# Synchronisation around the shared PSUM tensor psV in the Mamba input pass

A Trainium2 kernel in raw Bass, reviewed for correctness before it was run.

## The reference

~~~python
import numpy as np
import jax
import jax.numpy as jnp
def _softmax(x, axis=-1):
    return jax.nn.softmax(x, axis=axis)
def _gelu(x):
    return jax.nn.gelu(x, approximate=True)
def _silu(x):
    return jax.nn.silu(x)
def _sigmoid(x):
    return jax.nn.sigmoid(x)
def _layernorm(x, axis=-1, eps=1e-05):
    m = jnp.mean(x, axis=axis, keepdims=True)
    v = jnp.var(x, axis=axis, keepdims=True)
    return (x - m) / jnp.sqrt(v + eps)
def _scatter_add(tgt, idx, src, axis=0):
    return tgt.at[idx].add(src)
def _segment_sum(src, seg, n):
    return jax.ops.segment_sum(src, seg, n)
kernel_name = 'mk_flamingo_gated_d1_seqx_r2_793fd1'
def setup_inputs(seed: int=0):
    np.random.seed(seed)
    _w = jnp.asarray
    def _rec_inputs():
        import jax
        import jax.numpy as jnp
        _rk = jax.random.key(seed)
        x = 4.136e-05 + 0.9999 * jax.random.normal(jax.random.fold_in(_rk, 1), (4, 1024, 1024), jnp.float32)
        _lenS = 1024 - jax.random.randint(jax.random.fold_in(_rk, 7), (4,), 0, max(1, 1024 // 4) + 1, jnp.int32)
        _lenS2 = 1024 - jax.random.randint(jax.random.fold_in(_rk, 8), (4,), 0, max(1, 1024 // 4) + 1, jnp.int32)
        _ctx_1024P = jax.random.normal(jax.random.fold_in(_rk, 11), (4, 16, 512), jnp.float32)
        _ctx_1024c = jax.random.dirichlet(jax.random.fold_in(_rk, 511), 0.3 * jnp.ones((16,), jnp.float32), (4, 1024))
        _ctx_1024t = jnp.einsum('bsk,bkd->bsd', _ctx_1024c, _ctx_1024P)
        _ctx_1024t = _ctx_1024t * jax.lax.rsqrt(jnp.mean(jnp.square(_ctx_1024t)) + 1e-12) * 0.953939
        ctx_1024 = -0.000292821 + 1.00034 * (_ctx_1024t + 0.3 * jax.random.normal(jax.random.fold_in(_rk, 611), (4, 1024, 512), jnp.float32))
        _g = jax.random.normal(jax.random.fold_in(_rk, 9001), (2, 1), jnp.float32)
        _g = jnp.sign(_g) * jnp.maximum(jnp.abs(_g), 1.0) + (_g == 0) * 1.0
        g_xattn = _g[0]
        g_ffn = _g[1]
        return (x, ctx_1024, g_xattn, g_ffn)
    x, ctx_1024, g_xattn, g_ffn = _rec_inputs()
    def _L0_xattn_setup():
        import jax, jax.numpy as jnp
        import numpy as np
        import math
        B, L, DM = (2, 1024, 512)
        DS, DC, EXP = (16, 4, 2)
        DI = EXP * DM
        DR = math.ceil(DM / 16)
        DT_MIN, DT_MAX, DT_FLOOR = (0.001, 0.1, 0.0001)
        def _ssm_forward(hidden_states, z, in_proj_w, conv_w, conv_b, x_proj_w, dt_proj_w, dt_proj_b, A_log, D):
            b = hidden_states.shape[0]
            x = jnp.einsum('ed,bld->bel', in_proj_w, hidden_states)
            xp = jnp.pad(x, ((0, 0), (0, 0), (DC - 1, 0)))
            xc = jax.lax.conv_general_dilated(xp, conv_w[:, None, :], window_strides=(1,), padding='VALID', dimension_numbers=('NCH', 'OIH', 'NCH'), feature_group_count=DI)
            u = jax.nn.silu(xc + conv_b[None, :, None])
            x_dbl = jnp.einsum('ke,bel->bkl', x_proj_w, u)
            dt_lo = x_dbl[:, :DR]
            Bm = x_dbl[:, DR:DR + DS]
            Cm = x_dbl[:, DR + DS:]
            delta = jax.nn.softplus(jnp.einsum('er,brl->bel', dt_proj_w, dt_lo) + dt_proj_b[None, :, None])
            A = -jnp.exp(A_log)
            def step(state, xs):
                d_t, B_t, C_t, u_t = xs
                dA = jnp.exp(d_t[..., None] * A)
                state = state * dA + (d_t * u_t)[..., None] * B_t[:, None, :]
                y_t = jnp.einsum('ben,bn->be', state, C_t)
                return (state, y_t)
            xs = (jnp.moveaxis(delta, -1, 0), jnp.moveaxis(Bm, -1, 0), jnp.moveaxis(Cm, -1, 0), jnp.moveaxis(u, -1, 0))
            state0 = jnp.zeros((b, DI, DS), delta.dtype)
            _, ys = jax.lax.scan(step, state0, xs)
            y = jnp.moveaxis(ys, 0, -1)
            y = y + D[None, :, None] * u
            y = y * jax.nn.silu(z)
            return jnp.swapaxes(y, 1, 2)
        key = jax.random.key(seed)
        ks = jax.random.split(key, 8)
        hidden_states = jax.random.normal(ks[0], (B, L, DM), jnp.float32)
        z = jax.random.normal(ks[1], (B, DI, L), jnp.float32)
        in_proj_w = jax.random.normal(ks[2], (DI, DM), jnp.float32) * DM ** (-0.5)
        conv_w = jax.random.normal(ks[3], (DI, DC), jnp.float32) * DC ** (-0.5)
        conv_b = jnp.zeros((DI,), jnp.float32)
        x_proj_w = jax.random.normal(ks[4], (DR + 2 * DS, DI), jnp.float32) * DI ** (-0.5)
        dt_std = DR ** (-0.5)
        dt_proj_w = jax.random.uniform(ks[5], (DI, DR), jnp.float32, -dt_std, dt_std)
        dt = jnp.exp(jax.random.uniform(ks[6], (DI,), jnp.float32) * (math.log(DT_MAX) - math.log(DT_MIN)) + math.log(DT_MIN))
        dt = jnp.clip(dt, DT_FLOOR)
        dt_proj_b = dt + jnp.log(-jnp.expm1(-dt))
        A_log = jnp.log(jnp.broadcast_to(jnp.arange(1, DS + 1, dtype=jnp.float32), (DI, DS)))
        D = jnp.ones((DI,), jnp.float32)
        return dict(hidden_states=hidden_states, z=z, in_proj_w=in_proj_w, conv_w=conv_w, conv_b=conv_b, x_proj_w=x_proj_w, dt_proj_w=dt_proj_w, dt_proj_b=dt_proj_b, A_log=A_log, D=D)
    _L0_xattn_all = _L0_xattn_setup()
    _L0_xattn_in = {k: v for k, v in _L0_xattn_all.items() if k in ('in_proj_w', 'conv_w', 'conv_b', 'x_proj_w', 'dt_proj_w', 'dt_proj_b', 'A_log', 'D')}
    del _L0_xattn_all
    def _L0_ffn_setup():
        import jax, jax.numpy as jnp
        import numpy as np
        E = 32
        K = 4
        G = 4
        TG = 2
        H = 1024
        F = 512
        FS = 1024
        SCALE = 2.0
        B, S = (2, 512)
        N = B * S
        CAP = 2 * (N * K // E)
        def _gate(x, gate_w, gate_bias):
            logits = x @ gate_w.T
            scores = jax.nn.sigmoid(logits)
            sc = scores + gate_bias
            n = x.shape[0]
            grp = sc.reshape(n, G, E // G)
            group_scores = jax.lax.top_k(grp, 2)[0].sum(-1)
            _, gidx = jax.lax.top_k(group_scores, TG)
            gmask = jnp.zeros((n, G), sc.dtype).at[jnp.arange(n)[:, None], gidx].set(1.0)
            smask = jnp.repeat(gmask, E // G, axis=1)
            tmp = jnp.where(smask > 0, sc, 0.0)
            _, topk_idx = jax.lax.top_k(tmp, K)
            topk_w = jnp.take_along_axis(scores, topk_idx, axis=1)
            topk_w = topk_w / (topk_w.sum(-1, keepdims=True) + 1e-20)
            return (topk_idx, topk_w * SCALE)
        def _moe(x, topk_idx, topk_w, w1, w2, w3):
            n = x.shape[0]
            flat_e = topk_idx.reshape(-1)
            oh = jax.nn.one_hot(flat_e, E, dtype=jnp.int32)
            pos = (jnp.cumsum(oh, axis=0) * oh).sum(-1) - 1
            keep = pos < CAP
            slot = jnp.where(keep, pos, CAP)
            x_rep = jnp.repeat(x, K, axis=0)
            buf = jnp.zeros((E, CAP, H), x.dtype).at[flat_e, slot].set(x_rep, mode='drop')
            h = jax.nn.silu(jnp.einsum('ech,ehf->ecf', buf, w1)) * jnp.einsum('ech,ehf->ecf', buf, w3)
            ob = jnp.einsum('ecf,efh->ech', h, w2)
            y = ob[flat_e, jnp.minimum(slot, CAP - 1)]
            y = jnp.where(keep[:, None], y, 0.0)
            return (y.reshape(n, K, H) * topk_w[:, :, None]).sum(1)
        key = jax.random.key(seed)
        ks = jax.random.split(key, 9)
        w = 0.02
        return {'hidden_states': jax.random.normal(ks[0], (B, S, H), jnp.float32), 'gate_w': jax.random.normal(ks[1], (E, H), jnp.float32) * w, 'gate_bias': jax.random.normal(ks[2], (E,), jnp.float32) * w, 'w1': jax.random.normal(ks[3], (E, H, F), jnp.float32) * w, 'w2': jax.random.normal(ks[4], (E, F, H), jnp.float32) * w, 'w3': jax.random.normal(ks[5], (E, H, F), jnp.float32) * w, 'shared_gate': jax.random.normal(ks[6], (H, FS), jnp.float32) * w, 'shared_up': jax.random.normal(ks[7], (H, FS), jnp.float32) * w, 'shared_down': jax.random.normal(ks[8], (FS, H), jnp.float32) * w}
    _L0_ffn_all = _L0_ffn_setup()
    _L0_ffn_in = {k: v for k, v in _L0_ffn_all.items() if k in ('gate_w', 'gate_bias', 'w1', 'w2', 'w3', 'shared_gate', 'shared_up', 'shared_down')}
    del _L0_ffn_all
    return {'x': x, 'ctx_1024': ctx_1024, 'g_xattn': g_xattn, 'g_ffn': g_ffn, 'L0_xattn_in_proj_w': _L0_xattn_in['in_proj_w'], 'L0_xattn_conv_w': _L0_xattn_in['conv_w'], 'L0_xattn_conv_b': _L0_xattn_in['conv_b'], 'L0_xattn_x_proj_w': _L0_xattn_in['x_proj_w'], 'L0_xattn_dt_proj_w': _L0_xattn_in['dt_proj_w'], 'L0_xattn_dt_proj_b': _L0_xattn_in['dt_proj_b'], 'L0_xattn_A_log': _L0_xattn_in['A_log'], 'L0_xattn_D': _L0_xattn_in['D'], 'L0_ffn_gate_w': _L0_ffn_in['gate_w'], 'L0_ffn_gate_bias': _L0_ffn_in['gate_bias'], 'L0_ffn_w1': _L0_ffn_in['w1'], 'L0_ffn_w2': _L0_ffn_in['w2'], 'L0_ffn_w3': _L0_ffn_in['w3'], 'L0_ffn_shared_gate': _L0_ffn_in['shared_gate'], 'L0_ffn_shared_up': _L0_ffn_in['shared_up'], 'L0_ffn_shared_down': _L0_ffn_in['shared_down']}
def reference(x, ctx_1024, g_xattn, g_ffn, L0_xattn_in_proj_w, L0_xattn_conv_w, L0_xattn_conv_b, L0_xattn_x_proj_w, L0_xattn_dt_proj_w, L0_xattn_dt_proj_b, L0_xattn_A_log, L0_xattn_D, L0_ffn_gate_w, L0_ffn_gate_bias, L0_ffn_w1, L0_ffn_w2, L0_ffn_w3, L0_ffn_shared_gate, L0_ffn_shared_up, L0_ffn_shared_down):
    import jax
    import jax.numpy as jnp
    def _L0_xattn_ref(hidden_states, z, in_proj_w, conv_w, conv_b, x_proj_w, dt_proj_w, dt_proj_b, A_log, D):
        import jax, jax.numpy as jnp
        import numpy as np
        import math
        B, L, DM = (2, 1024, 512)
        DS, DC, EXP = (16, 4, 2)
        DI = EXP * DM
        DR = math.ceil(DM / 16)
        DT_MIN, DT_MAX, DT_FLOOR = (0.001, 0.1, 0.0001)
        def _ssm_forward(hidden_states, z, in_proj_w, conv_w, conv_b, x_proj_w, dt_proj_w, dt_proj_b, A_log, D):
            b = hidden_states.shape[0]
            x = jnp.einsum('ed,bld->bel', in_proj_w, hidden_states)
            xp = jnp.pad(x, ((0, 0), (0, 0), (DC - 1, 0)))
            xc = jax.lax.conv_general_dilated(xp, conv_w[:, None, :], window_strides=(1,), padding='VALID', dimension_numbers=('NCH', 'OIH', 'NCH'), feature_group_count=DI)
            u = jax.nn.silu(xc + conv_b[None, :, None])
            x_dbl = jnp.einsum('ke,bel->bkl', x_proj_w, u)
            dt_lo = x_dbl[:, :DR]
            Bm = x_dbl[:, DR:DR + DS]
            Cm = x_dbl[:, DR + DS:]
            delta = jax.nn.softplus(jnp.einsum('er,brl->bel', dt_proj_w, dt_lo) + dt_proj_b[None, :, None])
            A = -jnp.exp(A_log)
            def step(state, xs):
                d_t, B_t, C_t, u_t = xs
                dA = jnp.exp(d_t[..., None] * A)
                state = state * dA + (d_t * u_t)[..., None] * B_t[:, None, :]
                y_t = jnp.einsum('ben,bn->be', state, C_t)
                return (state, y_t)
            xs = (jnp.moveaxis(delta, -1, 0), jnp.moveaxis(Bm, -1, 0), jnp.moveaxis(Cm, -1, 0), jnp.moveaxis(u, -1, 0))
            state0 = jnp.zeros((b, DI, DS), delta.dtype)
            _, ys = jax.lax.scan(step, state0, xs)
            y = jnp.moveaxis(ys, 0, -1)
            y = y + D[None, :, None] * u
            y = y * jax.nn.silu(z)
            return jnp.swapaxes(y, 1, 2)
        return _ssm_forward(hidden_states, z, in_proj_w, conv_w, conv_b, x_proj_w, dt_proj_w, dt_proj_b, A_log, D)
    def _L0_ffn_ref(hidden_states, gate_w, gate_bias, w1, w2, w3, shared_gate, shared_up, shared_down):
        import jax, jax.numpy as jnp
        import numpy as np
        E = 32
        K = 4
        G = 4
        TG = 2
        H = 1024
        F = 512
        FS = 1024
        SCALE = 2.0
        B, S = (2, 512)
        N = B * S
        CAP = 2 * (N * K // E)
        def _gate(x, gate_w, gate_bias):
            logits = x @ gate_w.T
            scores = jax.nn.sigmoid(logits)
            sc = scores + gate_bias
            n = x.shape[0]
            grp = sc.reshape(n, G, E // G)
            group_scores = jax.lax.top_k(grp, 2)[0].sum(-1)
            _, gidx = jax.lax.top_k(group_scores, TG)
            gmask = jnp.zeros((n, G), sc.dtype).at[jnp.arange(n)[:, None], gidx].set(1.0)
            smask = jnp.repeat(gmask, E // G, axis=1)
            tmp = jnp.where(smask > 0, sc, 0.0)
            _, topk_idx = jax.lax.top_k(tmp, K)
            topk_w = jnp.take_along_axis(scores, topk_idx, axis=1)
            topk_w = topk_w / (topk_w.sum(-1, keepdims=True) + 1e-20)
            return (topk_idx, topk_w * SCALE)
        def _moe(x, topk_idx, topk_w, w1, w2, w3):
            n = x.shape[0]
            flat_e = topk_idx.reshape(-1)
            oh = jax.nn.one_hot(flat_e, E, dtype=jnp.int32)
            pos = (jnp.cumsum(oh, axis=0) * oh).sum(-1) - 1
            keep = pos < CAP
            slot = jnp.where(keep, pos, CAP)
            x_rep = jnp.repeat(x, K, axis=0)
            buf = jnp.zeros((E, CAP, H), x.dtype).at[flat_e, slot].set(x_rep, mode='drop')
            h = jax.nn.silu(jnp.einsum('ech,ehf->ecf', buf, w1)) * jnp.einsum('ech,ehf->ecf', buf, w3)
            ob = jnp.einsum('ecf,efh->ech', h, w2)
            y = ob[flat_e, jnp.minimum(slot, CAP - 1)]
            y = jnp.where(keep[:, None], y, 0.0)
            return (y.reshape(n, K, H) * topk_w[:, :, None]).sum(1)
        b, s, h = hidden_states.shape
        x = hidden_states.reshape(-1, h)
        topk_idx, topk_w = _gate(x, gate_w, gate_bias)
        out = _moe(x, topk_idx, topk_w, w1, w2, w3)
        shared = jax.nn.silu(x @ shared_gate) * (x @ shared_up) @ shared_down
        return (out + shared).reshape(b, s, h)
    x = x + jnp.tanh(g_xattn[0]) * _L0_xattn_ref(ctx_1024, _layernorm(x, axis=-1), L0_xattn_in_proj_w, L0_xattn_conv_w, L0_xattn_conv_b, L0_xattn_x_proj_w, L0_xattn_dt_proj_w, L0_xattn_dt_proj_b, L0_xattn_A_log, L0_xattn_D)
    x = x + jnp.tanh(g_ffn[0]) * _L0_ffn_ref(_layernorm(x, axis=-1), L0_ffn_gate_w, L0_ffn_gate_bias, L0_ffn_w1, L0_ffn_w2, L0_ffn_w3, L0_ffn_shared_gate, L0_ffn_shared_up, L0_ffn_shared_down)
    return x
_drawn_inputs = setup_inputs
def setup_inputs(seed=0):
    import zlib
    import numpy as np
    out = dict(_drawn_inputs(seed))
    spreads = {'L0_xattn_conv_b': (0.0, 0.1), 'L0_xattn_D': (1.0, 0.2)}
    factors = {'L0_xattn_dt_proj_w': 4.68}
    for name, (base, spread) in spreads.items():
        noise = np.random.default_rng([zlib.crc32(name.encode()), seed]).standard_normal(out[name].shape)
        drawn = base * np.exp(spread * noise) if base else spread * noise
        out[name] = jnp.asarray(drawn.astype(out[name].dtype))
    for name, factor in factors.items():
        out[name] = (out[name] * factor).astype(out[name].dtype)
    return out
~~~

## The kernel before

This version failed with a data race:

~~~text
PsumBankConflict: PSUM bank conflict (core 0): PE WRITE(psV) and the earlier Activation READ(psV) both use PSUM bank 4, partitions 0-31, and nothing orders them: the earlier instruction is Activation instruction #10 and engine PE is only synchronized with Activation instructions through #9. Two engines may not access one 2048-byte PSUM bank within the same 32-partition quadrant at the same time, reads included and whether or not their bytes overlap (here partitions 0-127 on Activation and 0-127 on PE): the bank is one single-ported RAM per partition and the hardware does not arbitrate. On trn2 the NEFF runs to completion and NRT reports TRAINIUM_NC_ERROR_TYPE_PSUM_COLLISION (NRT_EXEC_COMPLETED_WITH_ERR, code 1004), a colliding read can return corrupted data and a colliding Activation or DVE write is mostly dropped; measured for every pairing of a PE write, an Activation read or write and a DVE read or write in one block, clean across quadrants and across banks. Order the two with a semaphore wait, or put them on different banks. (neuron-cc's scheduler fences such pairs, in a pass concourse does not run; Tile serializes the accesses to each PSUM bank.)
Prior Instruction I-2009 : ACT Activation wait:S[p1_gate_transposed]>=1 out=[dt.float32@szT_set:[[1024, 128], [1, 1024]]] in=[dt.float32@psV_set:[[1024, 128], [1, 1024]], 0, 1, 0] func=ActivationFunctionType.Copy  update:S[p1_gate_copied]++1
[cut]
~~~

Parts that the change does not touch are left out, as marked.

~~~python
from contextlib import ExitStack
import concourse.bass as bass
from concourse import mybir
P = 128
B, L, DM = 4, 1024, 512
DI, NST, DR, DC = 1024, 16, 32, 4
H, F, FS = 1024, 512, 1024
NE, TOPK, NG, TG = 32, 4, 4, 2
CAP = 2 * (2 * 512 * TOPK // NE)
NT = B * L
SCALE, EPS = 2.0, 1e-5
ET = DI // P
KD = DM // P
KH = H // P
TT = NT // P
ST = NE * CAP // P
TPE = CAP // P
HB = 512
NEWTON = 3
ROOT = 3 + 3 * NEWTON
CHOICE = 21
ROUTE = CHOICE + 5
DROPPED = 1 << 16
TB = 32
NC = L // TB
GN = 4
ALU = mybir.AluOpType
ACT = mybir.ActivationFunctionType
# ... lines 29 to 32 left out
AX = mybir.AxisListType.X
# ... lines 34 to 47 left out
class Semaphores(list):
# ... lines 49 to 54 left out
    def __call__(self, name):
        self.append(self.nc.alloc_semaphore(name))
# ... lines 57 to 89 left out
def mamba_inputs(nc, io, dr):
    with ExitStack() as ctx:
        sb = lambda name, shape, dt=F32: ctx.enter_context(nc.sbuf_tensor(name, shape, dt))
        sem = Semaphores(nc, ctx)
        Q, SR, ZG = B * ET, 4, 4
        USILU, XP, ZS, SZT, DT, LOG, DUT = 1, 2, ZG, ZG + 1, ET + 2, ET + 4, ET + 6
# ... lines 96 to 117 left out
        stats = sb("stats", [P, 12])
        mv = sb("mv", [P, ZG, 2])
        rstd = sb("rstd", [P, 2, 2, ZG])
        root = sb("root", [P, 2, ZG])
        psX = [ctx.enter_context(nc.psum_tensor(f"psX{i}", [P, L], F32)) for i in range(2)]
        psV = ctx.enter_context(nc.psum_tensor("psV", [P, L], F32))
        psD = ctx.enter_context(nc.psum_tensor("psD", [DR + 2 * NST, L], F32))
        vT = psV[:].rearrange("p (t c) -> p t c", c=P)
        s_w = sem("p1_weights")
        s_first = sem("p1_first_operands")
        s_w2 = sem("p1_in_proj_rest")
        s_ctx = sem("p1_ctx_loaded")
        s_psx = sem("p1_in_projected")
        s_cv = sem("p1_conv_steps")
        s_conv = sem("p1_conv_done")
        s_u = sem("p1_u_ready")
        s_xp = sem("p1_xproj_done")
        s_xd = sem("p1_xd_ready")
        s_xdhi = sem("p1_xd_heads")
        s_xdlo = sem("p1_xd_rests")
        s_wdhi = sem("p1_dt_weight_heads")
        s_wdlo = sem("p1_dt_weight_rests")
        s_relu = sem("p1_relu_done")
        s_cst = sem("p1_c_stored")
        s_dt = sem("p1_step_sizes")
        s_abs = sem("p1_abs_done")
        s_exp = sem("p1_exp_done")
        s_ln = sem("p1_ln_done")
        s_cs = sem("p1_correction_steps")
        s_cor = sem("p1_correction")
        s_lc = sem("p1_log1p")
        s_dl = sem("p1_delta")
        s_du = sem("p1_du")
        s_dutr = sem("p1_du_transposed")
        s_duhi = sem("p1_du_heads")
        s_dulo = sem("p1_du_rests")
        s_dust = [sem(f"p1_du_stored{i}") for i in range(2)]
        s_st = [sem(f"p1_delta_stored{i}") for i in range(SR)]
        s_ust = [sem(f"p1_u_stored{i}") for i in range(2 * ET)]
        s_xs = sem("p1_x_loaded_for_stats")
        s_bn = sem("p1_bn_stats")
        s_fence = sem("p1_dve_gate")
        s_mv = sem("p1_mean_and_variance")
        s_rt = sem("p1_root_steps")
        s_z = sem("p1_z_scales")
        s_xz = [sem(f"p1_xz_loaded{i}") for i in range(2)]
        s_sz = sem("p1_gate")
        s_sztr = sem("p1_gate_transposed")
        s_szev = sem("p1_gate_copied")
        s_szst = sem("p1_gate_stored")
        s_bttr = sem("p1_b_transposed")
        s_bthi = sem("p1_b_heads")
        s_btlo = sem("p1_b_rests")
        s_btst = sem("p1_b_stored")
        s_a = sem("p1_a")
        s_a2 = sem("p1_a2")
        s_ast = sem("p1_a_stored")
        block = ctx.enter_context(nc.Block())
        f32 = lambda ap: ap.bitcast(F32)
        def steps(body):
            for s in range(Q + DUT + 1):
                body(s)
        def on_tile(s, lag, do):
            if 0 <= s - lag < Q:
                do(s - lag)
        def passed(s, lag):
            return min(max(s - lag + 1, 0), Q)
        def batch_at(s, et):
            return s // ET - 1 if s % ET == et and 0 < s // ET <= B else None
        def u_at(q, start=0, size=L):
            return u[:, (q // ET) % 2, q % ET, start:start + size]
        def times_u(eng, q):
            eng.wait_ge(s_dl, q + 1)
            eng.tensor_tensor(ebuf[:, q % SR, :], rbuf[:, q % SR, :], u_at(q), ALU.mult).then_inc(s_du, 1)
        tail = lambda q: q >= Q - LOG
        late = lambda q: q >= Q - ET
        def du_bank(q):
            bank = psX[q % 2] if q + DUT >= Q else psV
            return bank[:].rearrange("p (t c) -> p t c", c=P)
        def b_before(s):
            return min(max((s - 4) // ET, 0), B)
        @block.sync
        def _(sp):
            w_src = io["w_in"].rearrange("(k p) e -> p k e", p=P)
            ctx_src = io["ctxT"].rearrange("b (k p) l -> b p k l", p=P)
            sp.dma_start(w_in[:, :, 0:HB], w_src[:, :, 0:HB]).then_inc(s_first, 16)
            sp.dma_start(ctxT[:, 0, :, 0:HB], ctx_src[0][:, :, 0:HB]).then_inc(s_first, 16)
            for dst, src in ((w_x[:], io["w_x"].rearrange("(t p) k -> p t k", p=P)),
                             *((w_dt[k * DR:(k + 1) * DR], io["w_dt"]) for k in range(P // DR)),
                             (conv_w[:], io["conv_w"].rearrange("(t p) k -> p t k", p=P)),
                             (conv_b[:], io["conv_b"]), (dt_b[:], io["dt_b"]),
                             (a_neg[:], io["a_log_d"].rearrange("(t p) k -> p t k", p=P)), (ident[:], io["ident"])):
                sp.dma_start(dst, src).then_inc(s_w, 16)
            sp.dma_start(ctxT[:, 0, :, HB:L], ctx_src[0][:, :, HB:L]).then_inc(s_ctx, 16)
            sp.dma_start(w_in[:, :, HB:DI], w_src[:, :, HB:DI]).then_inc(s_w2, 16)
            def x_tile(q):
                return io["x"][q // ET, (q % ET) * P:(q % ET + 1) * P, :]
            def load_stats(q):
                after(sp, s_bn, q)
                sp.dma_start(xs[:], x_tile(q)).then_inc(s_xs, 16)
            def load_z(q):
                after(sp, s_sztr, q - 1)
                sp.dma_start(xz[:, q % 2, :], x_tile(q)).then_inc(s_xz[q % 2], 16)
            def load_ctx(b):
                after(sp, s_psx, (b - 1) * ET)
                sp.dma_start(ctxT[:, b % 2], ctx_src[b]).then_inc(s_ctx, 16)
            def store_u(q):
                sp.wait_ge(s_u, q + 1)
                sp.dma_start(dr["u"][q], u_at(q)).then_inc(s_ust[q % (2 * ET)], 16)
            def store_c(b):
                sp.wait_ge(s_xd, b + 1)
                sp.dma_start(dr["c"][b], xd[DR + NST:DR + 2 * NST, :]).then_inc(s_cst, 16)
            def store_b(b):
                sp.wait_ge(s_bthi, b + 1)
                sp.wait_ge(s_btlo, b + 1)
                for c in range(4):
                    sp.dma_start(dr["bT"][b, c].rearrange("(t p) n -> p t n", p=P), f32(bT[:, c % 2])).then_inc(s_btst, 16)
            def store_delta(q):
                sp.wait_ge(s_dl, q + 1)
                sp.dma_start(dr["dl"][q], rbuf[:, q % SR, :]).then_inc(s_st[q % SR], 16)
            def store_gate(q):
                sp.wait_ge(s_szev, q + 1)
                sp.dma_start(dr["szT"][q], szT[:]).then_inc(s_szst, 16)
            def store_du(q):
                for part, ready in ((0, s_duhi), (1, s_dulo)):
                    sp.wait_ge(ready, q + 1)
                    sp.dma_start(dr["duT"][q, part].rearrange("(t p) e -> p t e", p=P), f32(duT[:, part]))\
                        .then_inc(s_dust[part], 16)
            def step(s):
                on_tile(s, 0, load_stats)
                on_tile(s, DUT, store_du)
                if s % ET == 1 and s // ET + 1 < B:
                    load_ctx(s // ET + 1)
                on_tile(s, XP, store_u)
                on_tile(s, LOG + 1, store_delta)
                b = batch_at(s, 3)
                if b is not None:
                    store_c(b)
                b = batch_at(s, 4)
                if b is not None:
                    store_b(b)
                on_tile(s, ZS - 1, load_z)
                on_tile(s, SZT, store_gate)
            steps(step)
            sp.wait_ge(s_a2, 1)
            sp.dma_start(dr["a"].rearrange("t p n -> p t n"), a_neg[:]).then_inc(s_ast, 16)
            sp.wait_ge(s_ast, 16)
            sp.wait_ge(s_cst, 16 * B)
            sp.wait_ge(s_btst, 64 * B)
            for s in s_ust:
                sp.wait_ge(s, 16 * B // 2)
            for s in s_st:
                sp.wait_ge(s, 16 * Q // SR)
            for s in (*s_dust, s_szst):
                sp.wait_ge(s, 16 * Q)
        @block.tensor
        def _(pe):
            pe.wait_ge(s_first, 32)
            def in_proj(q, hb):
                b, et = q // ET, q % ET
                if et == 0 and hb == 0 and b:
                    pe.wait_ge(s_ctx, b * 16 + 16)
                if q == 0 and hb == 1:
                    pe.wait_ge(s_ctx, 16)
                if q == HB // P and hb == 0:
                    pe.wait_ge(s_w2, 16)
                if hb == 0:
                    after(pe, s_conv, q - 1)
                for k in range(KD):
                    mm = pe.matmul(psX[q % 2][:, hb * HB:(hb + 1) * HB], w_in[:, k, et * P:(et + 1) * P],
                                   ctxT[:, b % 2, k, hb * HB:(hb + 1) * HB], start=(k == 0), stop=(k == KD - 1))
                if hb:
                    mm.then_inc(s_psx, 1)
            def dt_proj(q):
                et = q % ET
                if et == 0:
                    pe.wait_ge(s_xdhi, 2 * (q // ET + 1))
                    pe.wait_ge(s_xdlo, 2 * (q // ET + 1))
                if q == 0:
                    pe.wait_ge(s_wdlo, 2)
                after(pe, s_duhi, min(passed(q + DT, DUT), Q - DUT))
                after(pe, s_dulo, min(passed(q + DT, DUT), Q - DUT))
                after(pe, s_szev, passed(q + DT - 1, SZT))
                after(pe, s_abs, q)
                after(pe, s_relu, q - (Q - ET))
                for hb in range(2):
                    mm = pe.matmul(psV[:, hb * HB:(hb + 1) * HB], w_dts[:, et * P:(et + 1) * P],
                                   xds[:, hb * HB:(hb + 1) * HB], start=True, stop=True)
                mm.then_inc(s_dt, 1)
            def x_proj(q):
                pe.wait_ge(s_u, q + 1)
                if q % ET == 0:
                    after(pe, s_xd, q // ET)
                    after(pe, s_xdlo, 2 * (q // ET))
                for hb in range(2):
                    mm = pe.matmul(psD[:, hb * HB:(hb + 1) * HB], w_x[:, q % ET, :], u_at(q, hb * HB, HB),
                                   start=(q % ET == 0), stop=(q % ET == ET - 1))
                mm.then_inc(s_xp, 1)
            def gate_transpose(q):
                pe.wait_ge(s_sz, q + 1)
                after(pe, s_abs, passed(q + SZT, DT))
                after(pe, s_relu, passed(q + SZT, DT) - (Q - ET))
                after(pe, s_bthi, b_before(q + SZT))
                after(pe, s_btlo, b_before(q + SZT))
                for t in range(ET):
                    mm = pe.transpose(vT[:, t, :], xz[:, q % 2, t * P:(t + 1) * P], ident[:])
                mm.then_inc(s_sztr, 1)
            def b_transpose(b):
                pe.wait_ge(s_xd, b + 1)
                after(pe, s_szev, passed((b + 1) * ET + 3, SZT))
                after(pe, s_abs, passed((b + 1) * ET + 3, DT))
                after(pe, s_relu, passed((b + 1) * ET + 3, DT) - (Q - ET))
                for t in range(ET):
                    mm = pe.transpose(vT[:, t, 0:NST], xd[DR:DR + NST, t * P:(t + 1) * P], ident[DR:DR + NST, DR:DR + NST])
                mm.then_inc(s_bttr, 1)
            def du_transpose(q):
                pe.wait_ge(s_du, q + 1)
                if q + DUT < Q:
                    after(pe, s_szev, passed(q + DUT - 1, SZT))
                    after(pe, s_abs, passed(q + DUT - 1, DT))
                    after(pe, s_bthi, b_before(q + DUT))
                    after(pe, s_btlo, b_before(q + DUT))
                else:
                    pe.wait_ge(s_conv, Q)
                    pe.wait_ge(s_duhi, q - 1)
                    pe.wait_ge(s_dulo, q - 1)
                for t in range(ET):
                    mm = pe.transpose(du_bank(q)[:, t, :], ebuf[:, q % SR, t * P:(t + 1) * P], ident[:])
                mm.then_inc(s_dutr, 1)
            def step(s):
                if s == 1:
                    pe.wait_ge(s_w, 16 * 10)
                on_tile(s, DUT, du_transpose)
                on_tile(s, 0, lambda q: in_proj(q, 0))
                on_tile(s, DT, dt_proj)
                on_tile(s, 0, lambda q: in_proj(q, 1))
                on_tile(s, SZT, gate_transpose)
                on_tile(s, XP, x_proj)
                b = batch_at(s, 3)
                if b is not None:
                    b_transpose(b)
            steps(step)
        @block.scalar
        def _(act):
            act.wait_ge(s_w, 16 * 10)
            act.activation(w_dts[:], w_dt, ACT.Copy).then_inc(s_wdhi, 1)
            act.activation(a_neg[:, :, 0:NST], a_neg[:, :, 0:NST], ACT.Exp).then_inc(s_a, 1)
            def low_rank(b):
                act.wait_ge(s_xp, b * ET + ET)
                after(act, s_cst, b * 16)
                after(act, s_bttr, b)
                after(act, s_dt, b * ET)
                for k in range(2):
                    act.activation(xds[k * DR:(k + 1) * DR, :], psD[0:DR, :], ACT.Copy).then_inc(s_xdhi, 1)
                act.activation(xd[:, :], psD[:, :], ACT.Copy).then_inc(s_xd, 1)
            def b_head(b):
                act.wait_ge(s_bttr, b + 1)
                after(act, s_btst, b * 64)
                act.activation(bT[:, 0], vT[:, :, 0:NST], ACT.Copy).then_inc(s_bthi, 1)
            def u_silu(q):
                act.wait_ge(s_conv, q + 1)
                act.activation(u_at(q), u_at(q), ACT.Silu).then_inc(s_u, 1)
            def z_silu(q):
                et, par = q % ZG, (q // ZG) % 2
                act.wait_ge(s_z, q // ZG + 1)
                act.wait_ge(s_xz[q % 2], (q // 2) * 16 + 16)
                act.activation(xz[:, q % 2, :], xz[:, q % 2, :], ACT.Silu, bias=rstd[:, par, 1, et:et + 1],
                               scale=rstd[:, par, 0, et:et + 1]).then_inc(s_sz, 1)
            def gate_copy(q):
                act.wait_ge(s_sztr, q + 1)
                after(act, s_szst, q * 16)
                act.activation(szT[:], vT, ACT.Copy).then_inc(s_szev, 1)
            def du_head(q):
                act.wait_ge(s_dutr, q + 1)
                after(act, s_dust[0], q * 16)
                act.activation(duT[:, 0], du_bank(q), ACT.Copy).then_inc(s_duhi, 1)
            def softplus(q):
                et = q % ET
                act.wait_ge(s_dt, q + 1)
                after(act, s_st[q % SR], (q // SR) * 16)
                after(act, s_dutr, q - SR + 1)
                if not late(q):
                    act.activation(rbuf[:, q % SR, :], psV[:, :], ACT.Relu, bias=dt_b[:, et:et + 1])
                act.activation(ebuf[:, q % SR, :], psV[:, :], ACT.Abs, bias=dt_b[:, et:et + 1]).then_inc(s_abs, 1)
                if q % 2:
                    act.wait_ge(s_abs, q + 1)
                    for e in (q - 1, q):
                        act.activation(ebuf[:, e % SR, :], ebuf[:, e % SR, :], ACT.Exp, scale=-1.0).then_inc(s_exp, 1)
                    act.wait_ge(s_exp, q + 1)
                    after(act, s_dl, q - SR + 1)
                    for e in (q - 1, q):
                        act.activation(lbuf[:, e % SR, :], ebuf[:, e % SR, :], ACT.Ln, bias=1.0).then_inc(s_ln, 1)
            def step(s):
                on_tile(s, DUT, du_head)
                on_tile(s, USILU, u_silu)
                on_tile(s, ZS, z_silu)
                b = batch_at(s, 2)
                if b is not None:
                    low_rank(b)
                on_tile(s, DT, softplus)
                on_tile(s, SZT, gate_copy)
                b = batch_at(s, 3)
                if b is not None:
                    b_head(b)
            steps(step)
        @block.vector
        def _(dve):
            cv = Steps(dve, s_cv, DC - 1)
            cs = Steps(dve, s_cs, 1)
            rt = Steps(dve, s_rt, 3 + 4 * NEWTON)
            def gate_stats(q):
                dve.wait_ge(s_xs, q * 16 + 16)
                after(dve, s_mv, q)
                dve.bn_stats(stats[:, 0:6], xs[:, 0:HB])
                dve.bn_stats(stats[:, 6:12], xs[:, HB:L]).then_inc(s_bn, 1)
                dve.wait_ge(s_bn, q + 1)
                dve.sem_inc(s_fence, 1)
                if q % ZG == 0:
                    after(dve, s_z, q // ZG)
                dve.bn_aggr(mv[:, q % ZG, :], stats[:, :]).then_inc(s_mv, 1)
            def gate_scales(g):
                rt.start(g)
                dve.wait_ge(s_mv, g * ZG + ZG)
                after(dve, s_sz, (g - 1) * ZG)
                inverse_roots(rt, dve, rstd[:, g % 2, 0, :], mv[:, :, 1], root)
                rt.end()
                dve.scalar_tensor_tensor(out=rstd[:, g % 2, 1, :], in0=mv[:, :, 0], scalar=-1.0,
                                         in1=rstd[:, g % 2, 0, :], op0=ALU.mult, op1=ALU.mult).then_inc(s_z, 1)
            def convolve(q):
                et, px = q % ET, psX[q % 2]
                dve.wait_ge(s_psx, q + 1)
                after(dve, s_ust[q % (2 * ET)], (q // (2 * ET)) * 16)
                after(dve, s_du, q - 2 * ET + 1)
                cv.start(q)
                cv.then(dve.tensor_scalar(u_at(q), px[:, :], conv_w[:, et, DC - 1:DC], conv_b[:, et:et + 1],
                                          ALU.mult, ALU.add))
                for k in range(1, DC):
                    ins = dve.scalar_tensor_tensor(out=u_at(q, k, L - k), in0=px[:, 0:L - k],
                                                   scalar=conv_w[:, et, DC - 1 - k:DC - k], in1=u_at(q, k, L - k),
                                                   op0=ALU.mult, op1=ALU.add)
                    if k < DC - 1:
                        cv.then(ins)
                    else:
                        ins.then_inc(s_conv, 1)
                cv.end()
            def correction(q):
                cs.start(q)
                dve.wait_ge(s_exp, q + 1)
                dve.wait_ge(s_ln, q + 1)
                after(dve, s_cor, q)
                cs.then(dve.tensor_scalar(cbuf[:], ebuf[:, q % SR, :], 1.0, 1.0, ALU.add, ALU.subtract))
                dve.tensor_tensor(ebuf[:, q % SR, :], ebuf[:, q % SR, :], cbuf[:], ALU.subtract).then_inc(s_cor, 1)
            def du_rest(q):
                dve.wait_ge(s_duhi, q + 1)
                after(dve, s_dust[1], q * 16)
                dve.tensor_tensor(duT[:, 1], du_bank(q), f32(duT[:, 0]), ALU.subtract).then_inc(s_dulo, 1)
            def relu(q):
                dve.wait_ge(s_dt, q + 1)
                after(dve, s_st[q % SR], (q // SR) * 16)
                dve.tensor_scalar(rbuf[:, q % SR, :], psV[:, :], dt_b[:, q % ET:q % ET + 1], 0.0, ALU.add,
                                  ALU.max).then_inc(s_relu, 1)
            def xd_rest(b):
                dve.wait_ge(s_xdhi, 2 * b + 2)
                for k in range(2):
                    dve.tensor_tensor(xds[(2 + k) * DR:(3 + k) * DR, :], psD[0:DR, :], f32(xds[0:DR, :]),
                                      ALU.subtract).then_inc(s_xdlo, 1)
            def b_rest(b):
                dve.wait_ge(s_bthi, b + 1)
                after(dve, s_btst, b * 64)
                dve.tensor_tensor(bT[:, 1], vT[:, :, 0:NST], f32(bT[:, 0]), ALU.subtract).then_inc(s_btlo, 1)
            def step(s):
                on_tile(s, DUT, du_rest)
                on_tile(s, 0, gate_stats)
                if s % ZG == ZG - 1 and s < Q:
                    gate_scales(s // ZG)
                if s == 0:
                    dve.wait_ge(s_a, 1)
                    dve.tensor_scalar(a_neg[:, :, 0:NST], a_neg[:, :, 0:NST], -1.0, None, ALU.mult).then_inc(s_a2, 1)
                    dve.wait_ge(s_w, 16 * 10)
                    dve.wait_ge(s_wdhi, 1)
                    for k in (1, 3):
                        dve.tensor_tensor(w_dts[k * DR:(k + 1) * DR], w_dt[k * DR:(k + 1) * DR],
                                          f32(w_dts[k * DR:(k + 1) * DR]), ALU.subtract).then_inc(s_wdlo, 1)
                b = batch_at(s, 2)
                if b is not None:
                    xd_rest(b)
                on_tile(s, LOG, correction)
                on_tile(s, LOG + 1, lambda q: times_u(dve, q) if tail(q) else None)
                on_tile(s, 0, convolve)
                on_tile(s, DT, lambda q: relu(q) if late(q) else None)
                b = batch_at(s, 3)
                if b is not None:
                    b_rest(b)
            steps(step)
        @block.gpsimd
        def _(pool):
            def delta(q):
                e = q % SR
                pool.wait_ge(s_ln, q + 1)
                pool.wait_ge(s_cor, q + 1)
                pool.tensor_tensor(lbuf[:, e, :], lbuf[:, e, :], ebuf[:, e, :], ALU.add).then_inc(s_lc, 1)
# ... lines 519 to 524 left out
def selective_scan(nc, io, dr):
    with ExitStack() as ctx:
        sb = lambda name, shape, dt=F32: ctx.enter_context(nc.sbuf_tensor(name, shape, dt))
        sem = Semaphores(nc, ctx)
        NU = B * ET
        SETS = NU * NST
        PARTS = 4
        CP = NC // PARTS
        HR = 3
        AHEAD, BEHIND = 3, 6
        GATED, ADDED, SKIPPED = 1, 3, 8
# ... lines 536 to 547 left out
        da = [ctx.enter_context(nc.psum_tensor(f"da{i}", [P, L], F32)) for i in range(2)]
        psb = ctx.enter_context(nc.psum_tensor("psb", [P, CP, TB, GN], F32))
        psy = ctx.enter_context(nc.psum_tensor("psy", [P, ET, P], F32))
# ... lines 551 to 757 left out
def shared_pass(nc, io, dr, part, slots, weights, out=None):
    route = part == 0
    with ExitStack() as ctx:
        nm = lambda name: f"{name}_s{part}"
        sb = lambda name, shape, dt=F32: ctx.enter_context(nc.sbuf_tensor(nm(name), shape, dt))
        ps = lambda name, shape: ctx.enter_context(nc.psum_tensor(nm(name), shape, F32))
        named = Semaphores(nc, ctx)
        sem = lambda name: named(nm(name))
        EG = NE // NG
        KF = HB // P
        WN = KH * HB
# ... lines 769 to 807 left out
        SUMS = TOPK + 1
        halves = (slice(0, WN // 2), slice(WN // 2, WN))
        NC = 8 if route else 2
# ... lines 811 to 1056 left out
        def _(dve):
            f32 = lambda ap: ap.bitcast(F32)
            XH = 4 if route else 2
# ... lines 1060 to 1191 left out
def experts(nc, io, dr):
    with ExitStack() as ctx:
        sb = lambda name, shape, dt=F32: ctx.enter_context(nc.sbuf_tensor(name, shape, dt))
        ps = lambda name, shape: ctx.enter_context(nc.psum_tensor(name, shape, F32))
        sem = Semaphores(nc, ctx)
        KF = F // P
        WN = KH * F
        IR, WR, XT = 4, 4, 4
# ... lines 1200 to 1232 left out
        ROUNDS = [("h", 0, 0), ("x", 0, 0), ("x", 0, 1), ("h", 1, 0), ("x", 1, 0), ("x", 1, 1)]
        NR = len(ROUNDS)
        HEAD = 2 * TPE
# ... lines 1236 to 1430 left out
def program(nc, io, out):
    assert FS == 2 * HB
    dt = lambda name, shape, t=F32: nc.dram_tensor(name, shape, t, kind="Internal").ap()
# ... lines 1434 to 1441 left out
    with (nc.sbuf_tensor("slots", [P, TT * TOPK], I32) as slots, nc.sbuf_tensor("weights", [P, TT * TOPK], F32) as weights):
# ... lines 1443 to 1445 left out
def kernel(x, ctx_1024, g_xattn, g_ffn, L0_xattn_in_proj_w, L0_xattn_conv_w, L0_xattn_conv_b, L0_xattn_x_proj_w,
# ... lines 1447 to 1464 left out
    io = {k: nc.dram_tensor("in_" + k, a.shape, mybir.dt.from_np(a.dtype), kind="ExternalInput").ap()
          for k, a in arrays.items()}
    out = nc.dram_tensor("out", (B, L, H), F32, kind="ExternalOutput").ap()
# ... lines 1468 to 1471 left out
~~~

## The change

The Mamba input pass time-shares one two-bank PSUM tensor, `psV`, between the gate transposes, the step-size projection, the B transposes and most of the du transposes, in a software pipeline over 32 tiles. The previous build let TensorE start a gate transpose while ScalarE was still copying the previous gate out of `psV`. This version makes each gate transpose wait until all earlier gate copies have finished. The rest of the schedule, the buffers and the arithmetic stay as they were.

~~~diff
--- before.py
+++ after.py
@@ -314,8 +314,9 @@
                                    start=(q % ET == 0), stop=(q % ET == ET - 1))
                 mm.then_inc(s_xp, 1)
             def gate_transpose(q):
                 pe.wait_ge(s_sz, q + 1)
+                after(pe, s_szev, q)
                 after(pe, s_abs, passed(q + SZT, DT))
                 after(pe, s_relu, passed(q + SZT, DT) - (Q - ET))
                 after(pe, s_bthi, b_before(q + SZT))
                 after(pe, s_btlo, b_before(q + SZT))
~~~

## The check

The check is the build for the chip, then a run in the instruction-level simulator with its race detector on. The run must end, and the outputs must be finite and agree with the reference within bounds. The ways it can end:

A. it passes
B. a data race: two accesses to the same memory (SBUF, PSUM or DRAM) that nothing orders, a PSUM bank conflict among them
C. a semaphore race: a wait that different increments can meet, or an increment or clear that is not ordered with a wait and can change what the wait sees
D. deadlock or hang: instructions wait on each other for ever, whether the build finds the cycle, the simulator stops, or the run times out
E. NaN or inf turns up in an output or on the way
F. wrong values: finite, but they differ from the reference by more than the check allows
G. a read of memory that was never written or still holds another tile's data, or an access out of bounds
H. the build refuses the kernel: no space, an operand or instruction that the hardware rules do not allow, or a check of the builder such as low-precision accumulation
I. the chip stops the program with an error

## The review, before the run

Constants: Q=32, ET=8, SZT=5, DT=10, LOG=12, DUT=14. In step s TensorE issues du_transpose(s-14), in_proj(s,0), dt_proj(s-10), in_proj(s,1), gate_transpose(s-5) and x_proj(s-2). When s is 11, 19, 27 or 35 it then issues b_transpose.

**The reported conflict.** ScalarE instruction #10 is gate_copy(0). gate_transpose(1) at s=6 knew only `s_sz` >= 2, which is z_silu(1), #9. The new `after(pe, s_szev, q)` demands q gate copies, so tiles 0..q-1 have left `psV`. This closes s=6..9, where no dt_proj stands in between.

**Does the new wait hang?** gate_copy(q-1) sits in ScalarE step q+4 and needs gate_transpose(q-1) and the store of gate q-2. Both come earlier than gate_transpose(q). From s=10 on, dt_proj already waits for the same count, `passed(s-1, SZT)` = s-5 = q. No new cycle appears.

**Other `psV` writers:**
- du_transpose, s=14..31, waits for gate copies through s-6, `s_abs` through s-11 and `b_before(s)`. All earlier readers are covered.
- gate_transpose waits for the same step's softplus and for `b_before(s)`. The du readers are covered through dt_proj. Safe now.
- b_transpose waits for the same step's gate copy, softplus and late relu. Safe.
- dt_proj waits on `s_duhi`, `s_dulo`, `s_szev`, `s_abs` and `s_relu`. It has no wait on `s_bthi` or `s_btlo`, so it relies on du_transpose having made that wait earlier in the step.

**Least trusted place: dt_proj just after a b_transpose.** b_transpose(0) ends s=11. At s=12 du_transpose has not begun, since it starts at s=14. in_proj(12,0) waits only for `s_conv` >= 11, which is convolve(10) in VectorE step 10.

dt_proj(2) then waits for `s_szev` >= 7 and `s_abs` >= 2. The first is gate_copy(6), in ScalarE step 11. The very next ScalarE instruction is b_head(0), `act.activation(bT[:, 0], vT[:, :, 0:NST], ACT.Copy)`, which reads both banks of `psV`. b_rest(0) on VectorE reads them as well.

Nothing TensorE has waited on covers either read. gate_transpose(7) does wait for `b_before(12)` = 1, but it comes after dt_proj(2). This is the same shape as the reported fault: a TensorE write against the next unsynchronised ScalarE read.

The gap returns at s=36. There du_transpose(22) uses `psX` and takes the `else` branch, which has no b waits. dt_proj(26) follows b_transpose(3) with `s_szev` >= 31, `s_abs` >= 26 and `s_relu` >= 2, all of which precede b_head(3) and b_rest(3). Steps 20 and 28 are covered by du_transpose.

**Read against read.** xd_rest waits only for `s_xdhi`, then VectorE reads `psD[0:DR, :]`. ScalarE may still be running `act.activation(xd[:, :], psD[:, :], ACT.Copy)` on the same banks and quadrant; this first happens at s=10. For q >= 24, VectorE `relu` and ScalarE Abs both read `psV` after the same `s_dt`. The Trainium skill's PSUM page counts ScalarE and VectorE reads of one bank and quadrant as a collision, and the tool message says "reads included".

**Checked and found safe:**
- `psX`: in_proj(q) waits for convolve(q-2). The tail du transposes wait for `s_conv` = Q and for du readers through q-2.
- `psD` rewrite: x_proj at each batch start waits for `s_xd` and `s_xdlo`.
- `szT`: gate_copy waits for `s_szst` = 16q. `xz`: load_z(q) waits for gate_transpose(q-2).
- `s_szev` has a single incrementer, +1 per tile, and a monotone wait.
- Shapes, dtypes and numerics are untouched by the added wait. The omitted later phases are unchanged, but the earlier stop at s=6 gives no evidence that they are clean.

Chances: A 6%, B 85%, C 2%, D 3%, E 0.5%, F 2%, G 0.5%, H 0.5%, I 0.5%.

Forecast: B.

## The result

The version failed with a data race.

~~~text
PsumBankConflict: PSUM bank conflict (core 0): DVE READ(psD) and the earlier Activation READ(psD) both use PSUM bank 6, partitions 0-31, and nothing orders them: the earlier instruction is Activation instruction #27 and engine DVE is only synchronized with Activation instructions through #26. Two engines may not access one 2048-byte PSUM bank within the same 32-partition quadrant at the same time, reads included and whether or not their bytes overlap (here partitions 0-63 on Activation and 0-31 on DVE): the bank is one single-ported RAM per partition and the hardware does not arbitrate. On trn2 the NEFF runs to completion and NRT reports TRAINIUM_NC_ERROR_TYPE_PSUM_COLLISION (NRT_EXEC_COMPLETED_WITH_ERR, code 1004), a colliding read can return corrupted data and a colliding Activation or DVE write is mostly dropped; measured for every pairing of a PE write, an Activation read or write and a DVE read or write in one block, clean across quadrants and across banks. Order the two with a semaphore wait, or put them on different banks. (neuron-cc's scheduler fences such pairs, in a pass concourse does not run; Tile serializes the accesses to each PSUM bank.)
Prior Instruction I-2081 : ACT Activation out=[dt.float32@xd_set:[[1024, 64], [1, 1024]]] in=[dt.float32@psD_set:[[1024, 64], [1, 1024]], 0, 1, 0] func=ActivationFunctionType.Copy  update:S[p1_xd_ready]++1
Current Instruction I-2894 : DVE TensorTensor wait:S[p1_xd_heads]>=2 out=[dt.float32r@xd_split_set+65536:[[1024, 32], [1, 1024]]] in=[dt.float32@psD_set:[[1024, 32], [1, 1024]], dt.float32@xd_split_set:[[1024, 32], [1, 1024]]] op=AluOpType.subtract  update:S[p1_xd_rests]++1
~~~

## The repair

A later version passed the same check. Against the failing version:

~~~diff
--- before.py
+++ after.py
@@ -292,18 +292,20 @@
                 et = q % ET
                 if et == 0:
                     pe.wait_ge(s_xdhi, 2 * (q // ET + 1))
                     pe.wait_ge(s_xdlo, 2 * (q // ET + 1))
                 if q == 0:
                     pe.wait_ge(s_wdlo, 2)
                 after(pe, s_duhi, min(passed(q + DT, DUT), Q - DUT))
                 after(pe, s_dulo, min(passed(q + DT, DUT), Q - DUT))
                 after(pe, s_szev, passed(q + DT - 1, SZT))
+                after(pe, s_bthi, b_before(q + DT))
+                after(pe, s_btlo, b_before(q + DT))
                 after(pe, s_abs, q)
                 after(pe, s_relu, q - (Q - ET))
                 for hb in range(2):
                     mm = pe.matmul(psV[:, hb * HB:(hb + 1) * HB], w_dts[:, et * P:(et + 1) * P],
                                    xds[:, hb * HB:(hb + 1) * HB], start=True, stop=True)
                 mm.then_inc(s_dt, 1)
             def x_proj(q):
                 pe.wait_ge(s_u, q + 1)
                 if q % ET == 0:
@@ -385,26 +387,29 @@
                 act.activation(xz[:, q % 2, :], xz[:, q % 2, :], ACT.Silu, bias=rstd[:, par, 1, et:et + 1],
                                scale=rstd[:, par, 0, et:et + 1]).then_inc(s_sz, 1)
             def gate_copy(q):
                 act.wait_ge(s_sztr, q + 1)
                 after(act, s_szst, q * 16)
                 act.activation(szT[:], vT, ACT.Copy).then_inc(s_szev, 1)
             def du_head(q):
                 act.wait_ge(s_dutr, q + 1)
                 after(act, s_dust[0], q * 16)
+                after(act, s_dulo, q)
                 act.activation(duT[:, 0], du_bank(q), ACT.Copy).then_inc(s_duhi, 1)
             def softplus(q):
                 et = q % ET
                 act.wait_ge(s_dt, q + 1)
                 after(act, s_st[q % SR], (q // SR) * 16)
                 after(act, s_dutr, q - SR + 1)
                 if not late(q):
                     act.activation(rbuf[:, q % SR, :], psV[:, :], ACT.Relu, bias=dt_b[:, et:et + 1])
+                else:
+                    act.wait_ge(s_relu, q + 1 - (Q - ET))
                 act.activation(ebuf[:, q % SR, :], psV[:, :], ACT.Abs, bias=dt_b[:, et:et + 1]).then_inc(s_abs, 1)
                 if q % 2:
                     act.wait_ge(s_abs, q + 1)
                     for e in (q - 1, q):
                         act.activation(ebuf[:, e % SR, :], ebuf[:, e % SR, :], ACT.Exp, scale=-1.0).then_inc(s_exp, 1)
                     act.wait_ge(s_exp, q + 1)
                     after(act, s_dl, q - SR + 1)
                     for e in (q - 1, q):
                         act.activation(lbuf[:, e % SR, :], ebuf[:, e % SR, :], ACT.Ln, bias=1.0).then_inc(s_ln, 1)
@@ -472,19 +477,19 @@
                 dve.wait_ge(s_duhi, q + 1)
                 after(dve, s_dust[1], q * 16)
                 dve.tensor_tensor(duT[:, 1], du_bank(q), f32(duT[:, 0]), ALU.subtract).then_inc(s_dulo, 1)
             def relu(q):
                 dve.wait_ge(s_dt, q + 1)
                 after(dve, s_st[q % SR], (q // SR) * 16)
                 dve.tensor_scalar(rbuf[:, q % SR, :], psV[:, :], dt_b[:, q % ET:q % ET + 1], 0.0, ALU.add,
                                   ALU.max).then_inc(s_relu, 1)
             def xd_rest(b):
-                dve.wait_ge(s_xdhi, 2 * b + 2)
+                dve.wait_ge(s_xd, b + 1)
                 for k in range(2):
                     dve.tensor_tensor(xds[(2 + k) * DR:(3 + k) * DR, :], psD[0:DR, :], f32(xds[0:DR, :]),
                                       ALU.subtract).then_inc(s_xdlo, 1)
             def b_rest(b):
                 dve.wait_ge(s_bthi, b + 1)
                 after(dve, s_btst, b * 64)
                 dve.tensor_tensor(bT[:, 1], vT[:, :, 0:NST], f32(bT[:, 0]), ALU.subtract).then_inc(s_btlo, 1)
             def step(s):
                 on_tile(s, DUT, du_rest)
~~~

## Which parts matter

Each of these was run through the same check:

- only the part of the repair at lines 481 to 481 (from `dve.wait_ge(s_xdhi, 2 * b + 2)`) of the failing version: failed with a data race ("PsumBankConflict: PSUM bank conflict (core 0): Activation READ(psV) and the earlier PE WRITE(psV) both use PSUM bank 4, partitions 0-31, and nothing orders them: the earlier instruction is PE instruction #189 and engine Activation is only synchronized with PE instructions through #184. Two engines may not access one 2048-byte PSUM bank within the same 32-partition quadrant at the same time, reads included and whether or not their bytes overlap (here partitions 0-127 on PE and 0-127 on Activation): the bank is one single-ported RAM per partition and the h")
- the repair without its part at lines 301 to 301 (from `after(pe, s_abs, q)`) of the failing version: failed with a data race ("PsumBankConflict: PSUM bank conflict (core 0): Activation READ(psV) and the earlier PE WRITE(psV) both use PSUM bank 4, partitions 0-31, and nothing orders them: the earlier instruction is PE instruction #189 and engine Activation is only synchronized with PE instructions through #184. Two engines may not access one 2048-byte PSUM bank within the same 32-partition quadrant at the same time, reads included and whether or not their bytes overlap (here partitions 0-127 on PE and 0-127 on Activation): the bank is one single-ported RAM per partition and the h")
- the repair without its part at lines 394 to 394 (from `act.activation(duT[:, 0], du_bank(q), ACT.Copy).then_inc(s_duhi, 1)`) of the failing version: failed with a data race ("RaceCondition: Single-core race (core 0) / WRITE(duT) without proper synchronization with prior op READ(duT) which is DVE instruction #423, but this WRITE is only synchronized with DVE instructions through #422. / Prior Instruction I-3710 : DVE TensorTensor wait:S[p1_du_stored1]>=288 out=[dt.float32r@duT_set+1024:[[2048, 128], [1, 1024]]] in=[dt.float32@psX0_set:[[1024, 128], [1, 1024]], dt.float32@duT_set:[[2048, 128], [1, 1024]]] op=AluOpType.subtract  update:S[p1_du_rests]++1")
- the repair without its part at lines 402 to 402 (from `act.activation(ebuf[:, q % SR, :], psV[:, :], ACT.Abs, bias=dt_b[:, et`) of the failing version: failed with a data race ("PsumBankConflict: PSUM bank conflict (core 0): DVE READ(psV) and the earlier Activation READ(psV) both use PSUM bank 4, partitions 0-31, and nothing orders them: the earlier instruction is Activation instruction #227 and engine DVE is only synchronized with Activation instructions through #226. Two engines may not access one 2048-byte PSUM bank within the same 32-partition quadrant at the same time, reads included and whether or not their bytes overlap (here partitions 0-127 on Activation and 0-127 on DVE): the bank is one single-ported RAM per partition")
- only the part of the repair at lines 301 to 301 (from `after(pe, s_abs, q)`) of the failing version: failed with a data race, as before
- only the part of the repair at lines 394 to 394 (from `act.activation(duT[:, 0], du_bank(q), ACT.Copy).then_inc(s_duhi, 1)`) of the failing version: failed with a data race, as before

## Why

**The fault.** `xd_rest` starts after `dve.wait_ge(s_xdhi, 2 * b + 2)`. That count is reached by the two head copies in `low_rank`.

The next ScalarE instruction is `act.activation(xd[:, :], psD[:, :], ACT.Copy).then_inc(s_xd, 1)`, which reads all 64 partitions of `psD`. `xd_rest` reads `psD[0:DR, :]`, in the same banks and the same quadrant. Nothing orders the two reads.

**The numbers.** ScalarE issues:
- 2 setup activations;
- one instruction in each of steps 1–3, giving 5;
- two in step 4, giving 7;
- three in each of steps 5–9, giving 22.

Step 10 issues `u_silu(9)` as #23, `z_silu(6)` as #24, the heads of `low_rank(0)` as #25 and #26, and the `xd` copy as #27. VectorE knows ScalarE through #26 and needs #27, which is the message. The output offset 65536 is partition 64 of `xds`, so the reader is the k = 0 subtract of `xd_rest(0)`.

The reviewed change touches only `gate_transpose` and has no part in this. The run now reaches step 10, where this older gap is met.

**What removes it.** `dve.wait_ge(s_xd, b + 1)` does. The `xd` copy follows both heads on ScalarE, so one wait covers all three reads. This is a real order on completion, not a silenced check. The repair without this line was not run. The 301-only and 394-only runs, which lack it, failed as before.

**The other parts cure separate faults.** None of them orders the `psD` pair, yet the check needs each of them.

*Line 301, the b waits in `dt_proj`.* Line 481 alone, and the repair without line 301, give the same message: TensorE #189 against an Activation read, with Activation synchronized through #184. TensorE issues:
- 8 matmuls in each of steps 0–1, giving 16;
- 10 in each of steps 2–4, giving 46;
- 18 in each of steps 5–9, giving 136;
- 20 in step 10, giving 156;
- 20 plus the 8 of `b_transpose(0)` in step 11, giving 184.

In step 12, `in_proj(12, 0)` is #185–188 and the first matmul of `dt_proj(2)` is #189. `b_head(0)` waits on `s_bttr`, hence on #184 only. `dt_proj(2)` did not wait for `b_head(0)`.

*Line 394, `after(act, s_dulo, q)` in `du_head`.* `du_rest` reads `duT[:, 0]`, and the next `du_head` overwrites it after waiting for `s_dutr` and the store of the heads, with no wait of its own on `s_dulo`. In the message, 288 = 16 × 18, so the reader is `du_rest(18)` and the overwriter is `du_head(19)`. Before that, TensorE's `s_dulo` waits covered the pair indirectly. They stop at `Q - DUT` = 18 in `dt_proj`. `du_transpose(19)` also asks for only 18, which reaches `du_rest(17)`.

*Line 402, the `else` branch in `softplus`.* Late `relu` on VectorE and Abs on ScalarE both read `psV` after the same `s_dt`. The message says Activation #227 with VectorE synchronized through #226. ScalarE stands at 30 after step 10, 40 after step 11 and 54 after step 13. Steps 14–31 add 152, giving 206, and steps 32–33 add 15, giving 221. Step 34 issues `du_head(20)`, `z_silu(30)`, the three of `low_rank(3)` (#224–226), then the Abs of `softplus(24)` as #227.

**Not settled.** The two waits added at line 301 were not run apart. `b_rest` itself waits on `s_bthi`, so `s_btlo` alone may suffice there.

## On a chip

Yes, whenever the two reads overlap in time: the Trainium skill's PSUM page reports ScalarE-read against VectorE-read on one bank and quadrant raising PSUM_COLLISION in every execute of its overlapping-stream measurement, with mostly wrong data for colliding readers. The tool message likewise gives code 1004 and possible corruption. This kernel was not run on a chip, so whether its reads overlap there is not shown.

## The review in hindsight

The letter was right, and the review named the failing pair, with its trip: "xd_rest waits only for `s_xdhi`", then the `xd` copy on the same banks, "this first happens at s=10".

The ranking went wrong. "Least trusted place: dt_proj just after a b_transpose" is a real fault, which the 481-only run reports next, but the review itself placed it at s=12. Comparing its own two step numbers would have put `psD` first. The read-against-read pair of late `relu` and Abs was confirmed too, by the run without line 402.

One hazard was missed. The tail was closed with "for du readers through q-2", but only for `psX`. `duT` was never listed. `du_head` writes `duT[:, 0]` after waits on `s_dutr` and `s_dust[0]`, with none on `s_dulo`, while `du_rest` of the tile before may still be reading it. With the tail waiting only through q-2, that reader is uncovered at tile 19, and the code shows it.

## What to carry to other kernels

After curing one PSUM conflict, list every access pair on each bank and quadrant, reads against reads included. The Trainium skill's PSUM page counts ScalarE and VectorE reads that overlap there as a collision. When one engine reads one bank and quadrant of a PSUM tensor several times in a row, a second reader of that bank and quadrant on another engine should wait on the last of those reads, not on the one that made its operand. Where buffers share a pipeline, check the steps in which an intermediate instruction is absent or its wait count is capped: the order it lent elsewhere may be gone there.
